# A change to a kernel

A Trainium2 kernel in raw Bass. Each change is traced through the code before it is run; then its result is given, and at the end why.

## The inputs

From the reference program:

~~~python
kernel_name = 'mk_gps_d1_gnn_r8_c30f04'
~~~

The reference program's inputs, by name, type and shape:

~~~text
x: float32 [1250, 512]
src: int32 [20000]
dst: int32 [20000]
L0_gnn_eps: float32 []
L0_gnn_W1: float32 [512, 1024]
L0_gnn_b1: float32 [1024]
L0_gnn_g1: float32 [1024]
L0_gnn_be1: float32 [1024]
L0_gnn_W2: float32 [1024, 512]
L0_gnn_b2: float32 [512]
L0_gnn_g2: float32 [512]
L0_gnn_be2: float32 [512]
L0_mix_Wq: float32 [512, 512]
L0_mix_bq: float32 [512]
L0_mix_Wk: float32 [512, 512]
L0_mix_bk: float32 [512]
L0_mix_Wv: float32 [512, 512]
L0_mix_bv: float32 [512]
L0_mix_Wp: float32 [512, 512]
L0_mix_bp: float32 [512]
L0_ffn_hash_proj: float32 [4, 512, 64]
L0_ffn_W1: float32 [64, 512, 256]
L0_ffn_W2: float32 [64, 256, 512]
~~~

## The kernel

This version passes the check below. Parts that the changes do not touch are left out, as marked.

~~~python
import concourse.bass as bass
from concourse import mybir
from contextlib import ExitStack
F32 = mybir.dt.float32
I32 = mybir.dt.int32
U32 = mybir.dt.uint32
BF16 = mybir.dt.bfloat16
F16 = mybir.dt.float16
F32R = mybir.dt.float32r
ALU = mybir.AluOpType
ACT = mybir.ActivationFunctionType
AX = mybir.AxisListType
N = 1250
NT = 10
D = 512
# ... lines 16 to 24 left out
NX, NY = 9, 6
CH = [(0, 418), (418, 416), (834, 416)]
NEXP = 64
CAP = 156
def rows(i):
    return min(128, N - 128 * i)
# ... lines 31 to 44 left out
def front_schedule():
# ... lines 46 to 65 left out
        xt = k - (3.0 if i else 1.5)
# ... lines 67 to 116 left out
    at(last + 0.3, "wide")
# ... lines 118 to 120 left out
        at(last + 4.3 + 2.6 * i, "pa", i)
    for t in range(8):
# ... lines 123 to 128 stand in the diff
        for b in banks:
            filled[b] += 1
        plan[key] = [(b, filled[b]) for b in banks]
    mix, nb = 0, 0
    for step in order:
        kind = step[0]
        if kind == "xt":
# ... lines 136 to 154 left out
        elif kind in ("flag", "z"):
            fill(step, 6 if kind == "flag" else (4, 5, 0)[step[1]])
        elif kind == "kvt":
            fill(step, 0)
        elif kind in ("m", "p"):
            fill(step, nb % 8)
            nb += 1
    for t in range(8):
# ... lines 163 to 177 stand in the diff
    for step in expert_order():
        r = step[1]
        fill(step, {"tr": 0, "up": 2, "down": 4, "hid": 6}[step[0]] + r % 2)
    return plan
def expert_order():
    order = [("tr", 0)]
# ... lines 184 to 190 left out
def gnn_mix_moe(nc, x_in, edg_in, chk_in, low_in, w1g, w2g, wqkvp, hp_in, vec_in, brow_in, cst_in, we_in, out):
    xn_d = nc.dram_tensor("xn_rows", [N, D], F32, kind="Internal").ap()
    xx_d = nc.dram_tensor("xx_rows", [N, D], F32, kind="Internal").ap()
    y_d = nc.dram_tensor("y_rows", [2 * N, D], F32, kind="Internal").ap()
    with ExitStack() as ctx:
        def sb(name, shape, dt=F32):
            return ctx.enter_context(nc.sbuf_tensor(name, shape, dt))
        def sem(name):
            return ctx.enter_context(nc.semaphore("s_" + name))
        mm, transpose = nc.tensor.matmul, nc.tensor.transpose
        V, A, G = nc.vector, nc.scalar, nc.gpsimd
# ... lines 202 to 206 left out
        BIG1 = sb("BIG1", [128, SPLIT])
        BIG2 = sb("BIG2", [128, END - SPLIT])
        def big(first, size):
            return BIG1[:, first:first + size] if first < SPLIT else BIG2[:, first - SPLIT:first - SPLIT + size]
# ... lines 211 to 215 left out
        XA = sb("XA", [128, NT, D])
        CST = sb("CST", [128, 743])
        VEC = sb("VEC", [128, 45])
        XG4 = sb("XG4", [128, D])
        KSUM = sb("KSUM", [128, D])
        KVB = sb("KVB", [128, 4, 128])
        KSB = sb("KSB", [128, 4, 128])
# ... lines 223 to 226 left out
        FLAGI = sb("FLAGI", [1, 4], I32)
        EST = sb("EST", [128, 4])
        DC = sb("DC", [128, 2])
        IC = sb("IC", [128, 2], I32)
        ST = sb("ST", [128, NT, 6])
        MV = sb("MV", [128, NT, 2])
        RR = sb("RR", [128, NT])
        NM = sb("NM", [128, NT])
# ... lines 235 to 241 left out
        TRIB = sb("TRIB", [128, 128], BF16)
        ONEB = sb("ONEB", [128, 128], BF16)
        TIDX = sb("TIDX", [128, 32], I32)
        SCIDX = sb("SCIDX", [128, 32], I32)
        PS = ctx.enter_context(nc.psum_tensor("PS", [128, 8, 512], F32))
        IDN = CST[:, 0:128]
        TRI = CST[:, 128:256]
        IOTA = CST[:, 256:544]
# ... lines 250 to 256 stand in the diff
        bv = VEC[:, 41:45]
        XT0, XN0, AT0, QT0, KK0, TM0, RW0, BR0, OH0 = 0, 10000, 20240, 27896, 32896, 34944, 36992, 41088, 42112
# ... lines 259 to 295 left out
        H2 = by(big(XT0, 5000), 4)
        HP = by(big(XT0 + 5000, 1024), 4)
        ZERO = KVB[:, :, :].rearrange("p r e -> p (r e)")
        XNF = XN
        GXW = big(TM0, 512)
        OHW = big(TM0 + 512, 256)
# ... lines 302 to 340 stand in the diff
        HT = TM2[:, 3, :].rearrange("p (s d) -> p s d", s=2)
        XTT = [a[:, :, :].rearrange("p r e -> p (r e)") for a in (KSB, KVB)]
        YS = [RB[:, 0:512], RB[:, 512:1024], *RT5[NX - 4:NX + NY - 6]]
# ... lines 344 to 349 left out
        order = front_schedule()
        plan = bank_plan(order)
        ro = expert_order()
        def at_of(key):
            return plan[key][0]
        full = [sem(f"full{b}") for b in range(8)]
        moved = [sem(f"moved{b}") for b in range(8)]
        sd_row = [sem(f"d_row{i}") for i in range(NT)]
        sd_edg, sd_cst, sd_vec, sd_brow, sd_w1, sd_hp, sd_w2, sd_yz, sd_out = (
            sem("d_" + n) for n in ("edg", "cst", "vec", "brow", "w1", "hp", "w2", "yz", "out"))
        sd_w = {n: sem("d_w" + n) for n in "kvqp"}
        sd_xxs = [sem(f"d_xxs{q}") for q in range(4)]
        sd_we = [sem(f"d_we{q}") for q in range(NR)]
        sd_xg = [sem(f"d_xg{q}") for q in range(NX)]
        sd_ys = [sem(f"d_ys{q}") for q in range(NY)]
        (s_pool, s_key, s_dif, s_oh, s_soa, s_sod, s_koh, s_st, s_sq, s_rr, s_xn, s_xh, s_xl, s_res0, s_kr, s_ke,
         s_phi, s_ksum, s_g, s_ope, s_qr, s_qe, s_q, s_atr, s_agg, s_hth, s_htl, s_qz, s_qzl,
         s_kvt, s_mh) = (
# ... lines 368 to 377 stand in the diff
        ra.update({n: fu[n] for n in ("idx", "row", "dve")})
        M2 = CAP - 64
        EX = big(20240, 2048)
        L2 = big(22288, 20 * M2).rearrange("p (a q) -> p a q", a=20)
        R2F = big(24336, 20 * NEXP).rearrange("p (a e) -> p a e", a=20)
        V2 = big(26384, NEXP)[0:M2, :]
# ... lines 384 to 386 left out
        IT, IS = big(26640, 1)[0:M2, :].bitcast(I32), big(26641, 1)[0:M2, :].bitcast(I32)
# ... lines 388 to 404 left out
        def tensor(pe):
# ... lines 406 to 409 left out
            def bank(key):
                b, use = at_of(key)
                if use > 1:
                    pe.wait_ge(moved[b], use - 1)
                return b, use
# ... lines 415 to 559 left out
            for t in range(8):
                for c, (o, w) in enumerate(CH):
                    b, use = bank(("h1", t, c))
                    if c == 0:
                        pe.wait_ge(s_w1s, t + 1)
                    if t == 0:
                        pe.wait_ge(s_htl, 4 * c + 4)
                    for k in range(4):
                        f = slice(128 * k, 128 * k + 128)
# ... lines 569 to 574 stand in the diff
                    for c, (o, w) in enumerate(CH):
                        b, use = at_of(("h2", t, c))
                        if ks[0] == 0:
                            pe.wait_ge(moved[b], use - 1)
                        for k in ks:
                            if t == 0 and c == 0:
                                pe.wait_ge(s_w2s, k + 1)
                                pe.wait_ge(s_h1s, k + 1)
                            ins = products(PS[:, b, 0:w], W2H[:, k, f], W2L[:, k, f], H1H[k][:, o:o + w], H1L[k][:, o:o + w],
# ... lines 584 to 631 stand in the diff
                mm(PS[:, b, 0:32], LQ[:, j, :], RPH[:, j, :], start=(j == 0), stop=False)
                ins = mm(PS[:, b, 0:32], LQ[:, j, :], RPL[:, j, :], start=False, stop=(j == 19))
            ins.then_inc(full[b], 1)
            b, use = at_of("most")
            pe.wait_ge(moved[b], use - 1)
            pe.wait_ge(s_most, 1)
            transpose(PS[0:1, b, 0:128], EST[:, 3:4], IDN).then_inc(full[b], 1)
            for step in ro:
# ... lines 640 to 642 left out
                if kind == "tr":
                    pe.wait_ge(sd_xg[r % NX], 16 * (r // NX + 1))
                    for k in range(4):
                        ins = transpose(PS[:, b, 128 * k:128 * k + 128], XG[r % NX][:, 128 * k:128 * k + 128], IDN)
                elif kind == "up":
# ... lines 648 to 652 left out
                    for k in range(4):
                        for j in range(2):
                            buf = ring[slot(2 * r + j)]
# ... lines 656 to 675 left out
        def vector(dve):
            done = [0]
            def link(ins):
                done[0] += 1
                ins.then_inc(s_link, 1)
                dve.wait_ge(s_link, done[0])
# ... lines 682 to 866 left out
            def norm(t, s, m, key, buf, gam, bet):
# ... lines 868 to 874 left out
                V.tensor_scalar(m[:, 2:3], m[:, 1:2], 1e-5, None, ALU.add).then_inc(s_nv, 1)
                dve.wait_ge(s_ns, t + 1)
# ... lines 877 to 879 left out
                V.tensor_tensor(m[:, 7:8], bet, m[:, 6:7], ALU.subtract).then_inc(s_nb, 1)
            for t in range(8):
                if t >= 2:
                    dve.wait_ge(s_relu, t - 1)
# ... lines 884 to 889 left out
                V.tensor_tensor(W2L[:, t, :], W2[:, t, :], W2Hf[:, t, :], ALU.subtract).then_inc(s_w2s, 1)
                for q in ([t - 1] if t else []) + ([7] if t == 7 else []):
                    for c, (o, w) in enumerate(CH):
# ... lines 893 to 999 stand in the diff
            dve.wait_ge(moved[b], use)
            V.tensor_copy(FLAGI[0:1, 1:2], FLAG[0:1, 1:2]).then_inc(s_res, 1)
# ... lines 1002 to 1015 left out
            most = dve.value_load(FLAGI[0:1, 1:2], min_val=0, max_val=2 * N)
# ... lines 1017 to 1024 left out
        def scalar(act):
# ... lines 1026 to 1033 left out
            for step in order:
# ... lines 1035 to 1113 left out
                elif kind == "qzh":
# ... lines 1115 to 1117 left out
                    A.copy(QZH[:, r, o:o + w], QT[:, r, o:o + w]).then_inc(s_qz, 1)
                elif kind == "hth":
# ... lines 1120 to 1122 left out
                    A.copy(HTH[:, f, o:o + w], XT[:, f, o:o + w]).then_inc(s_hth, 1)
                elif kind == "mh":
                    r, (b, use) = step[1], at_of(("m", step[1]))
                    act.wait_ge(full[b], use)
                    A.copy(MH[:, r, :], PS[:, b, :]).then_inc(s_mh, 1)
                elif kind == "w1h":
                    t = step[1]
                    if t == 0:
                        act.wait_ge(sd_w1, 16)
                    A.copy(W1H[:, t, :], W1[:, t, :]).then_inc(s_w1h, 1)
            def norm(t, m, buf):
# ... lines 1134 to 1140 stand in the diff
                    act.wait_ge(full[b], use)
                    A.activation(H1[t][:, o:o + w], PS[:, b, 0:w], ACT.Identity, bias=b1[:, t:t + 1]).then_inc(moved[b], 1)
                norm(t, BMV[:, t % 2, :], H1[t])
                for q in ([t - 1] if t else []) + ([7] if t == 7 else []):
                    act.wait_ge(s_relu, q + 1)
# ... lines 1146 to 1148 left out
                    for c, (o, w) in enumerate(CH):
                        A.copy(H1H[q][:, o:o + w], H1[q][:, o:o + w]).then_inc(s_h1h, 1)
            for t in range(4):
                for c, (o, w) in enumerate(CH):
                    b, use = at_of(("h2", t, c))
# ... lines 1154 to 1179 stand in the diff
                if kind == "tr":
                    act.wait_ge(full[b], use)
# ... lines 1182 to 1189 stand in the diff
                    if r >= 2:
                        bh, uh = at_of(("hid", r - 2))
                        act.wait_ge(full[bh], uh)
                    A.activation(HG[:, s, :], PS[:, b, 0:256], ACT.Gelu).then_inc(moved[b], 1)
            end_of_experts(act)
            most = act.value_load(FLAGI[0:1, 1:2], min_val=0, max_val=2 * N)
# ... lines 1196 to 1203 left out
            act.wait_ge(sd_yz, 16 * 20)
            act.wait_ge(sd_out, 16 * NT)
        def gpsimd(pool):
            G.memset(MV[:, :, :], 1.0).then_inc(s_pool, 1)
            G.memset(big(AT0, 6390), 0.0)
            G.memset(EPS[:, :], 1e-5).then_inc(s_pool, 1)
            G.memset(ONEB[:, :], 1.0).then_inc(s_pool, 1)
            G.memset(KVB[:, 0, :], 1.0).then_inc(s_pool, 1)
            for step in order:
                kind = step[0]
                if kind == "phi":
# ... lines 1215 to 1217 left out
                    if i == 0:
                        G.tensor_copy(KSUM[:, :], u).then_inc(s_ksum, 1)
                    else:
                        pool.wait_ge(s_ksum, i)
                        G.tensor_tensor(KSUM[0:n, :], KSUM[0:n, :], u, ALU.add).then_inc(s_ksum, 1)
                elif kind == "wide":
                    pool.wait_ge(s_key, NKEY["flag"])
                    far = pool.value_load(FLAGI[0:1, 0:1], min_val=0, max_val=2000)
                    with pool.If(far >= WIN):
                        wide_pool(pool)
# ... lines 1228 to 1249 stand in the diff
            pool.wait_ge(moved[b], use)
            pool.wait_ge(sd_yz, 16 * 20)
            for r in range(32):
                if r + NX < 32:
# ... lines 1254 to 1260 left out
            most = pool.value_load(FLAGI[0:1, 1:2], min_val=0, max_val=2 * N)
# ... lines 1262 to 1314 left out
            def link(ins):
                n[0] += 1
                ins.then_inc(ra["dve"], 1)
                eng.wait_ge(ra["dve"], n[0])
# ... lines 1319 to 1352 left out
        def wide_pool(eng):
            eng.wait_ge(ra["s"], 16 * NT)
            with eng.Fori(0, ET):
                eng.wait_ge(ra["idx"], 1)
                eng.sem_clear(ra["idx"])
                G.indirect_dma_start(out=GXW, out_offset=None, in_=xn_d[:, :],
                                     in_offset=bass.IndirectOffsetOnAxis(ap=IC[:, 0:1], axis=0)).then_inc(fu["xg"], 16)
# ... lines 1360 to 1385 left out
        def full_dve(eng):
            n = [0]
            def link(ins):
# ... lines 1389 to 1399 stand in the diff
            link(V.tensor_copy(V2, PS[0:M2, 0, 0:NEXP]))
            link(V.tensor_scalar(V3, V2, 1.0, -1.0, ALU.max, ALU.add))
            link(V.tensor_copy(T2, V3))
            link(V.tensor_scalar(T2, T2, 1, None, ALU.arith_shift_right))
            link(V.tensor_scalar(V3, V2, 0.5, 8192.0, ALU.is_lt, ALU.mult))
            link(V.scalar_tensor_tensor(V3, V2, -1.0, V3, ALU.add, ALU.add))
            link(V.tensor_copy(S2, V3))
            eng.sem_clear(fu["dve"])
            with eng.Fori(0, NEXP) as e:
# ... lines 1409 to 1415 left out
                V.tensor_copy(XTT[0][:, :].rearrange("p (k n) -> p k n", k=4)[:, :, 0:M2],
                              PS[:, 0, :].rearrange("p (k n) -> p k n", k=4)[:, :, 0:M2]).then_inc(fu["xc"], 1)
# ... lines 1418 to 1421 left out
        def full_pool(eng):
            with eng.Fori(0, NEXP):
                take(eng, "idx", 1)
                G.indirect_dma_start(out=XG[0][0:M2, :], out_offset=None, in_=xx_d[:, :],
                                     in_offset=bass.IndirectOffsetOnAxis(ap=IT, axis=0)).then_inc(fu["xg"], 16)
# ... lines 1427 to 1470 left out
def constants(np):
# ... lines 1472 to 1475 left out
    c[:, 256:544] = np.arange(288)[None, :]
    c[:, 544:672] = (p[:, None] // 64) == (p[None, :] // 64)
# ... lines 1478 to 1484 stand in the diff
            c[:, 702 + 2 * i + k] = v // 16 * 16
            c[:, 722 + 2 * i + k] = v % 16
    return c
def kernel(**inputs):
# ... lines 1489 to 1510 left out
    brow = np.concatenate([np.broadcast_to(g[k][None, :], (128, D)) for k in ("L0_mix_bk", "L0_mix_bp")],
                          axis=1)
# ... lines 1513 to 1524 left out
    ins, args = {}, []
# ... lines 1526 to 1533 left out
~~~

## The check

Each version is built for the chip and then run in the instruction-level simulator with its race detector on. The run must end, and the outputs must be finite and agree with the reference within bounds. A version can fail by a data race, a semaphore race, a deadlock, NaN or inf, wrong values, a read of memory that it has not written, or a refusal by the build. The simulator fills memory that was never written with NaN and refuses most reads of bytes that still belong to an earlier tile.

## Change 1, to the kernel above

~~~diff
--- before.py
+++ after.py
@@ -123,6 +123,24 @@
         at(last + 4.4 + 2.6 * t, "w1h", t)
         at(last + 5.4 + 2.6 * t, "w1l", t)
     return [step for _, _, step in sorted(due)]
+GROUPS = [(0, 4), (4, 8), (8, NT)]
+ARGMAX = [(0, 6), (6, NT)]
+STATS = [(0, 6), (6, NT)]
+def route_order():
+    order = [("lgp", 0), ("lgp", 1), ("lgp", 2)]
+    for i in range(6):
+        order += [("rt", i), ("lgt", i)] if i < 3 else [("lgp", i), ("lgt", i), ("rt", i)]
+        order += [("lgc", i), ("xac", i), ("sta", i)]
+    order += [("rv", 0), ("am", 0)]
+    for i in (6, 7):
+        order += [("rt", i), ("xac", i)]
+    for i in range(6, NT):
+        order += [("lgp", i), ("lgt", i), ("lgc", i)]
+    order += [("rs", 0), ("sta", 6), ("sta", 7), ("am", 1)] + [("nrm", i) for i in range(4)]
+    for i in (8, 9):
+        order += [("rt", i), ("xac", i)]
+    order += [("pick",), ("nrm", 4), ("nrm", 5), ("sta", 8), ("sta", 9), ("rv", 1), ("rs", 1)]
+    return order + [("nrm", i) for i in range(6, NT)]
 def bank_plan(order):
     filled, plan = [0] * 8, {}
     def fill(key, *banks):
@@ -163,15 +181,16 @@
         for c in range(3):
             fill(("h1", t, c), nb % 8)
             nb += 1
+    keys = []
     for t in range(4):
-        for c in range(3):
-            fill(("h2", t, c), nb % 8)
-            nb += 1
-    for i in range(-2, NT + 3):
-        for key, q in (("rt", i + 2), ("rc", i - 2), ("rb", i - 1)):
-            if 0 <= q < NT:
-                fill((key, q), nb % 8)
-                nb += 1
+        keys += [("h2", t, c) for c in range(3)]
+        keys += [("xat", t - 1, g) for g in range(3)] if t else []
+        keys += ["hpm"] if t == 1 else []
+    keys += [("xat", 3, g) for g in range(3)]
+    keys += [({"lgp": "lg", "rt": "rt"}[step[0]], step[1]) for step in route_order() if step[0] in ("lgp", "rt")]
+    for key in keys:
+        fill(key, nb % 8)
+        nb += 1
     for key in ("below0", "below1", "slots", "most"):
         fill(key, nb % 8)
         nb += 1
@@ -250,7 +269,6 @@
         BD = CST[:, 544:672]
         VAL = CST[:, 672:682]
         AID = CST[:, 682:702]
-        AHI, ALO = CST[:, 702:722], CST[:, 722:742]
         ONE = CST[:, 742:743]
         b1, g1, be1 = VEC[:, 0:8], VEC[:, 8:16], VEC[:, 16:24]
         b2, g2, be2, bq = VEC[:, 24:28], VEC[:, 28:32], VEC[:, 32:36], VEC[:, 36:40]
@@ -302,39 +320,37 @@
         IOTAW = IOTA[:, 0:250]
         TM2 = by(big(40720, 2048), 4)
         RB = big(42768, 1152)
-        MX = RB[:, 0:320].rearrange("p (i h e) -> p i h e", i=NT, h=4)
-        MI = RB[:, 320:640].bitcast(U32).rearrange("p (i h e) -> p i h e", i=NT, h=4)
-        LG = RB[:, 640:1152].rearrange("p (s n) -> p s n", s=2)
-        XX = [TM2[:, 0, :], TM2[:, 1, :], XG4[:, :], KSB[:, :, :].rearrange("p r e -> p (r e)")]
+        XX = [TM2[:, 0, :], XG4[:, :], *(a[:, :, :].rearrange("p r e -> p (r e)") for a in (KSB, KVB))]
         RT = big(XT0, 4608)
-        S1 = big(18312, 1416)
+        LG = big(41232, 2560).rearrange("p (a e) -> p a e", a=4 * NT)
+        WIN1, WIN2 = (big(43792 + 160 * q, 160).rearrange("p (i a b) -> p i a b", i=NT, a=4) for q in range(2))
+        IOTB, REV = big(44112, 32).bitcast(BF16), big(44144, 32).bitcast(BF16)
+        AHL = big(44176, 20).bitcast(BF16)
+        AHI, ALO = AHL[:, 0:20], AHL[:, 20:40]
+        S1 = big(18312, 1928)
         off = [0]
         def scr(n):
             off[0] += n
             return S1[:, off[0] - n:off[0]]
-        SC8 = scr(80).rearrange("p (i e) -> p i e", i=NT)
-        T8 = scr(80).rearrange("p (i e) -> p i e", i=NT)
-        TI = scr(80).bitcast(U32).rearrange("p (i e) -> p i e", i=NT)
-        CAND = scr(40).rearrange("p (i h) -> p i h", i=NT)
-        TOP = scr(20).rearrange("p (i k) -> p i k", i=NT)
-        SEL = scr(20).rearrange("p (i k) -> p i k", i=NT)
-        SELI = scr(20).bitcast(I32)
-        ODD = scr(20)
-        PAIR = scr(20)
-        POS = scr(20).rearrange("p (i k) -> p i k", i=NT)
-        QP = scr(20)
+        IOTAQ = scr(64).bitcast(F16)
+        BEFORE = scr(16).rearrange("p (a b) -> p a b", a=4)
+        SAME = scr(20)
+        MX, IR, RANK = scr(40), scr(40), scr(40)
+        PICK = scr(80).rearrange("p (i k h) -> p i k h", i=NT, k=2)
+        REST = scr(20)
+        SEL = scr(10).bitcast(BF16)
+        SELI, ODDI = scr(20).bitcast(I32), scr(20).bitcast(I32)
+        ODD, SIGN, BASE, PAIR = scr(20), scr(20), scr(20), scr(20)
+        RAW, POSf, QS = scr(20), scr(20), scr(20)
+        QP = scr(10).bitcast(F16)
+        OHS = scr(320).bitcast(BF16).rearrange("p (i e) -> p i e", i=NT)
+        EQB = scr(768).bitcast(BF16).rearrange("p (a e) -> p a e", e=NEXP)
         OHE = RT[:, 0:640].bitcast(BF16).rearrange("p (i k e) -> p i k e", i=NT, k=2)
-        OHS = scr(320).bitcast(BF16).rearrange("p (i e) -> p i e", i=NT)
         PRD = RT[:, 640:1920].rearrange("p (i k e) -> p i k e", i=NT, k=2)
         LQ = RT[:, 1920:3200].bitcast(BF16).rearrange("p (a q) -> p a q", a=20)
-        RP = RT[:, 3200:3520].bitcast(BF16).rearrange("p (a r) -> p a r", a=20)
-        RPH = RT[:, 3520:3840].bitcast(BF16).rearrange("p (a r) -> p a r", a=20)
-        VIDX = RT[:, 3840:3904].rearrange("p (a r) -> p a r", a=2)
-        RPL = scr(320).bitcast(BF16).rearrange("p (a r) -> p a r", a=20)
-        SAME = scr(10).rearrange("p (i k) -> p i k", i=NT)
-        SELf = SEL.rearrange("p i k -> p (i k)")
-        POSf = POS.rearrange("p i k -> p (i k)")
-        EQ = T8.rearrange("p i (k h) -> p i k h", k=2)
+        RP, RPH, RPL = (RT[:, 3200 + 320 * q:3520 + 320 * q].bitcast(BF16).rearrange("p (a r) -> p a r", a=20)
+                        for q in range(3))
+        VIDX = RT[:, 4200:4264].rearrange("p (a r) -> p a r", a=2)
         RT5 = [RT[:, q:q + D] for q in range(0, 4608, D)]
         XG = [TM2[:, 0, :], TM2[:, 1, :], TM2[:, 2, :], XG4[:, :], *RT5[0:NX - 4]]
         HG = S1[:, 900:1412].rearrange("p (s d) -> p s d", s=2)
@@ -368,10 +384,10 @@
             sem(n) for n in ("pool", "key", "dif", "oh", "soa", "sod", "koh", "st", "sq", "rr", "xn", "xh", "xl", "res0",
                              "kr", "ke", "phi", "ksum", "g", "ope", "qr", "qe", "q", "atr",
                              "agg", "hth", "htl", "qz", "qzl", "kvt", "mh"))
-        (s_link, s_w1h, s_w1s, s_w2s, s_nv, s_ns, s_nb, s_relu, s_h1h, s_h1s, s_rb, s_rv, s_rs, s_xx, s_best, s_ohs, s_lq,
+        (s_link, s_w1h, s_w1s, s_w2s, s_nv, s_ns, s_nb, s_relu, s_h1h, s_h1s, s_rv, s_rs, s_nrm, s_nrm2, s_sel, s_par, s_lgz, s_ohs, s_lq,
          s_tidx, s_res, s_most) = (
-            sem(n) for n in ("link", "w1h", "w1s", "w2s", "nv", "ns", "nb", "relu", "h1h", "h1s", "rb", "rv", "rs", "xx",
-                             "best", "ohs", "lq", "tidx", "res", "most"))
+            sem(n) for n in ("link", "w1h", "w1s", "w2s", "nv", "ns", "nb", "relu", "h1h", "h1s", "rv", "rs", "nrm", "nrm2", "sel",
+                             "par", "lgz", "ohs", "lq", "tidx", "res", "most"))
         fu = {n: sem("fu_" + n) for n in
               ("load", "idx", "w", "row", "xt", "xc", "up", "gelu", "down", "yc", "sc", "xg", "ys", "hid", "dve", "tab", "end")}
         ra = {n: sem("ra_" + n) for n in ("one", "sum", "end", "x", "t", "u", "s")}
@@ -569,6 +585,14 @@
                         ins = products(PS[:, b, 0:w], W1H[:, t, f], W1L[:, t, f], HTH[:, k, o:o + w], HTL[:, k, o:o + w],
                                        k == 0, k == 3)
                     ins.then_inc(full[b], 1)
+            def rows_of_x(f):
+                pe.wait_ge(s_res0, NT)
+                for g, (a, e) in enumerate(GROUPS):
+                    b, use = bank(("xat", f, g))
+                    for i in range(a, e):
+                        ins = transpose(PS[:, b, 128 * (i - a):128 * (i - a) + rows(i)], XA[0:rows(i), i, 128 * f:128 * f + 128],
+                                        IDN[0:rows(i), 0:rows(i)])
+                    ins.then_inc(full[b], 1)
             for t in range(4):
                 f = slice(128 * t, 128 * t + 128)
                 for ks in (range(4), range(4, 8)):
@@ -584,48 +608,50 @@
                                            k == 0, k == 7)
                         if ks[0] == 4:
                             ins.then_inc(full[b], 1)
-            for i in range(-2, NT + 3):
-                if i + 2 < NT:
-                    q, n, (b, use) = i + 2, rows(i + 2), at_of(("rt", i + 2))
-                    pe.wait_ge(moved[b], use - 1)
+                if t:
+                    rows_of_x(t - 1)
+                if t == 1:
+                    pe.wait_ge(sd_hp, 16)
+                    pe.wait_ge(s_pool, 6)
+                    b, use = bank("hpm")
                     for k in range(4):
-                        if q == 0:
-                            pe.wait_ge(s_relu, 8 + k + 1)
-                        ins = transpose(PS[0:n, b, 128 * k:128 * k + 128], H2[:, k, 128 * q:128 * q + n], IDN)
+                        ins = mm(PS[:, b, 0:256], XG4[:, 0:128], HP[:, k, :], start=(k == 0), stop=(k == 3))
                     ins.then_inc(full[b], 1)
-                if 0 <= i - 2 < NT:
-                    q, n, (b, use) = i - 2, rows(i - 2), at_of(("rc", i - 2))
-                    xt = TM2[:, 2 + q % 2, :].rearrange("p (k n) -> p k n", k=4)
-                    bx, ux = at_of(("rb", q))
-                    pe.wait_ge(moved[bx], ux)
-                    if q == 0:
-                        pe.wait_ge(sd_hp, 16)
-                    pe.wait_ge(moved[b], use - 1)
+            rows_of_x(3)
+            for step in route_order():
+                kind = step[0]
+                if kind in ("lgp", "lgt"):
+                    i, n, g = step[1], rows(step[1]), step[1] // 4
+                    if kind == "lgp":
+                        b, use = bank(("lg", i))
+                        bh, uh = at_of("hpm")
+                        pe.wait_ge(moved[bh], uh)
+                    b, use = at_of(("lg", i))
+                    for t in range(3) if kind == "lgp" else (3,):
+                        bx, ux = at_of(("xat", t, g))
+                        pe.wait_ge(moved[bx], ux)
+                        ins = mm(PS[0:n, b, 0:256], H2[:, t, 128 * i:128 * i + n], HP[:, t, :], start=(t == 0), stop=(t == 3))
+                    if kind == "lgt":
+                        ins.then_inc(full[b], 1)
+                elif kind == "rt":
+                    i, n, (b, use) = step[1], rows(step[1]), bank(step)
                     for k in range(4):
-                        ins = mm(PS[0:n, b, 0:256], xt[:, k, 0:n], HP[:, k, :], start=(k == 0), stop=(k == 3))
-                    ins.then_inc(full[b], 1)
-                if 0 <= i - 1 < NT:
-                    q, n, (b, use) = i - 1, rows(i - 1), at_of(("rb", i - 1))
-                    pe.wait_ge(s_xx, q + 1)
-                    pe.wait_ge(moved[b], use - 1)
-                    for k in range(4):
-                        ins = transpose(PS[:, b, 128 * k:128 * k + n], XX[q % 4][0:n, 128 * k:128 * k + 128],
-                                        IDN[0:n, 0:n])
+                        ins = transpose(PS[0:n, b, 128 * k:128 * k + 128], H2[:, k, 128 * i:128 * i + n], IDN)
                     ins.then_inc(full[b], 1)
             pe.wait_ge(s_pool, 3)
             pe.wait_ge(s_ohs, 2)
-            for i in range(NT):
-                b, use = at_of(f"below{i // 5}")
-                o = 64 * (i % 5)
-                if i % 5 == 0:
-                    pe.wait_ge(moved[b], use - 1)
-                for j in range(i):
-                    mm(PS[:, b, o:o + 64], ONEB[:, :], OHS[:, j, :], start=(j == 0), stop=False)
-                ins = mm(PS[:, b, o:o + 64], TRIB[:, :], OHS[:, i, :], start=(i == 0), stop=True)
-                if i % 5 == 4:
-                    ins.then_inc(full[b], 1)
-            b, use = at_of("slots")
-            pe.wait_ge(moved[b], use - 1)
+            b, use = bank("below0")
+            mm(PS[:, b, 0:512], TRIB[:, :], OHS[:, 0:8, :], start=True, stop=False)
+            for q in range(1, 8):
+                ins = mm(PS[:, b, 64 * q:512], ONEB[:, :], OHS[:, 0:8 - q, :], start=False, stop=(q == 7))
+            ins.then_inc(full[b], 1)
+            b, use = bank("below1")
+            mm(PS[:, b, 0:128], TRIB[:, :], OHS[:, 8:10, :], start=True, stop=False)
+            for q in range(1, 9):
+                mm(PS[:, b, 0:128], ONEB[:, :], OHS[:, 8 - q:10 - q, :], start=False, stop=False)
+            mm(PS[:, b, 64:128], ONEB[:, :], OHS[:, 0, :], start=False, stop=True).then_inc(full[b], 1)
+            b, use = bank("slots")
+            pe.wait_ge(s_par, 6)
             for j in range(20):
                 if j % 10 == 0:
                     pe.wait_ge(s_lq, j // 10 + 1)
@@ -893,107 +919,121 @@
                         dve.wait_ge(s_h1h, 3 * q + c + 1)
                         ins = V.tensor_tensor(H1L[q][:, o:o + w], H1[q][:, o:o + w], H1Hf[q][:, o:o + w], ALU.subtract)
                     ins.then_inc(s_h1s, 1)
+            def add_x(f):
+                for g, (a, e) in enumerate(GROUPS):
+                    o, w = 128 * a, min(128 * e, N) - 128 * a
+                    b, use = at_of(("xat", f, g))
+                    dve.wait_ge(full[b], use)
+                    dve.wait_ge(s_relu, 9 + f if f < 3 else 12 + g)
+                    V.tensor_tensor(H2[:, f, o:o + w], H2[:, f, o:o + w], PS[:, b, 0:w], ALU.add).then_inc(moved[b], 1)
+            V.tensor_copy(TRIB[:, :], TRI).then_inc(s_ohs, 1)
+            V.tensor_copy(IOTB, IOTA[:, 0:64])
+            V.tensor_scalar(REV, IOTA[:, 0:64], -1.0, 64.0, ALU.mult, ALU.add)
+            V.tensor_copy(AHL, CST[:, 702:742])
+            V.tensor_copy(IOTAQ[:, 0:64], IOTA[:, 0:64])
+            V.tensor_scalar(IOTAQ[:, 64:128], IOTA[:, 64:128], -1.0, 63.0, ALU.mult, ALU.add)
+            V.tensor_tensor(BEFORE, IOTA[:, 0:4].unsqueeze(1).broadcast_to([128, 4, 4]),
+                            IOTA[:, 0:4].unsqueeze(2).broadcast_to([128, 4, 4]), ALU.is_lt)
+            link(V.memset(SAME, 0.0))
             for t in range(4):
                 if t >= 2:
                     dve.wait_ge(s_relu, 8 + t - 1)
                 norm(8 + t, t % 2, BMV[:, t % 2, :], ("h2", t), H2[:, t, :], g2[:, t:t + 1], be2[:, t:t + 1])
-            V.tensor_copy(TRIB[:, :], TRI).then_inc(s_ohs, 1)
-            link(V.memset(RB[:, 0:640], 0.0))
-            link(V.memset(MV[:, :, :], 1.0))
-            for i in range(-2, NT + 3):
-                a, d = 0 <= i < NT, 0 <= i - 3 < NT
-                if a:
-                    n, (b, use) = rows(i), at_of(("rt", i))
-                    if i == 0:
-                        dve.wait_ge(s_res0, NT)
+                if t:
+                    add_x(t - 1)
+                if t == 1:
+                    b, use = at_of("hpm")
                     dve.wait_ge(full[b], use)
-                    V.tensor_tensor(XA[0:n, i, :], PS[0:n, b, :], XA[0:n, i, :], ALU.add).then_inc(moved[b], 1)
-                if d:
-                    q, m = i - 3, rows(i - 3)
-                    l = [LG[0:m, q % 2, 64 * h:64 * h + 64] for h in range(4)]
-                    bl, ul = at_of(("rc", q))
-                    dve.wait_ge(moved[bl], ul)
-                    for h in range(4):
-                        ins = V.max(MX[0:m, q, h, :], l[h])
-                    ins.then_inc(s_rb, 1)
-                if a:
+                    V.tensor_tensor(HP, HP, PS[:, b, 0:256].unsqueeze(1).broadcast_to([128, 4, 256]),
+                                    ALU.subtract).then_inc(moved[b], 1)
+            V.memset(LG[96:128, 36:40, :], 0.0).then_inc(s_lgz, 1)
+            add_x(3)
+            def pick():
+                mx = MX.rearrange("p (i h) -> p i h", i=NT)
+                other = mx.unsqueeze(2).broadcast_to([128, NT, 4, 4])
+                own = mx.unsqueeze(3).broadcast_to([128, NT, 4, 4])
+                V.tensor_tensor(WIN1, other, own, ALU.is_ge)
+                link(V.tensor_tensor(WIN2, other, own, ALU.is_gt))
+                link(V.tensor_tensor(WIN1, WIN1, BEFORE.unsqueeze(1).broadcast_to([128, NT, 4, 4]), ALU.mult))
+                link(V.tensor_tensor(WIN1, WIN1, WIN2, ALU.max))
+                link(V.tensor_reduce(RANK.unsqueeze(2), WIN1.rearrange("p i a b -> p (i a) b"), AX.X, ALU.add))
+                link(V.tensor_tensor(PICK, RANK.rearrange("p (i h) -> p i h", i=NT).unsqueeze(2).broadcast_to([128, NT, 2, 4]),
+                                     IOTA[:, 0:2].unsqueeze(1).unsqueeze(3).broadcast_to([128, NT, 2, 4]), ALU.is_equal))
+                link(V.tensor_tensor(PICK, PICK, IR.rearrange("p (i h) -> p i h", i=NT).unsqueeze(2).broadcast_to([128, NT, 2, 4]),
+                                     ALU.mult))
+                link(V.tensor_reduce(REST.unsqueeze(2), PICK.rearrange("p i k h -> p (i k) h"), AX.X, ALU.add))
+                V.scalar_tensor_tensor(SEL.rearrange("p (i k) -> p i k", i=NT), REST.rearrange("p (i k) -> p i k", i=NT), -1.0,
+                                       VAL.unsqueeze(2).broadcast_to([128, NT, 2]), ALU.mult, ALU.add).then_inc(s_sel, 1)
+                dve.wait_ge(s_sel, 1)
+                b, use = at_of(("rt", NT - 1))
+                dve.wait_ge(full[b], use)
+                link(V.tensor_tensor(OHE, IOTB.unsqueeze(1).unsqueeze(1).broadcast_to([128, NT, 2, NEXP]),
+                                     SEL.rearrange("p (i k) -> p i k", i=NT).unsqueeze(3).broadcast_to([128, NT, 2, NEXP]),
+                                     ALU.is_equal))
+                V.tensor_tensor(OHS, OHE[:, :, 0, :], OHE[:, :, 1, :], ALU.add).then_inc(s_ohs, 1)
+                link(V.tensor_copy(SELI, SEL))
+                V.tensor_scalar(ODDI, SELI, 1, None, ALU.bitwise_and).then_inc(s_sel, 1)
+                dve.wait_ge(s_sel, 2)
+                V.tensor_scalar(SELI, SELI, 1, None, ALU.arith_shift_right).then_inc(s_sel, 1)
+                pairs = SEL.rearrange("p (i k) -> p i k", i=NT)
+                V.tensor_tensor(SAME.rearrange("p (i k) -> p i k", i=NT)[:, :, 1:2], pairs[:, :, 0:1], pairs[:, :, 1:2],
+                                ALU.is_equal).then_inc(s_sel, 1)
+                dve.wait_ge(s_sel, 3)
+                link(V.tensor_copy(PAIR, SELI))
+                V.tensor_tensor(RP, IOTA[:, 0:32].unsqueeze(1).broadcast_to([128, 20, 32]),
+                                PAIR.unsqueeze(2).broadcast_to([128, 20, 32]), ALU.is_equal).then_inc(s_sel, 1)
+            for step in route_order():
+                kind = step[0]
+                if kind == "am":
+                    a, e = ARGMAX[step[1]]
+                    m = slice(4 * a, 4 * e)
+                    b, use = at_of(("lg", e - 1))
                     dve.wait_ge(moved[b], use)
-                    V.bn_stats(ST[0:n, i, :], XA[0:n, i, :]).then_inc(s_st, 1)
-                if d:
-                    dve.wait_ge(s_rb, q + 1)
-                    for h in range(2):
-                        V.max_index(MI[0:m, q, h, :], MX[0:m, q, h, :], l[h])
-                if a:
-                    dve.wait_ge(s_st, NT + i + 1)
-                    link(V.bn_aggr(MV[0:n, i, :], ST[0:n, i, :]))
-                if d:
-                    V.max_index(MI[0:m, q, 2, :], MX[0:m, q, 2, :], l[2])
-                if a:
-                    V.tensor_scalar(RR[:, i:i + 1], MV[:, i, 1:2], 1e-5, None, ALU.add).then_inc(s_rv, 1)
-                if d:
-                    V.max_index(MI[0:m, q, 3, :], MX[0:m, q, 3, :], l[3]).then_inc(s_best, 1)
-                if 0 <= i - 1 < NT:
-                    q, n = i - 1, rows(i - 1)
-                    dve.wait_ge(s_rs, q + 1)
-                    link(V.reciprocal(RR[:, q:q + 1], RR[:, q:q + 1]))
-                    if q >= 4:
-                        bx, ux = at_of(("rb", q - 4))
-                        dve.wait_ge(full[bx], ux)
-                        dve.wait_ge(sd_xxs[q % 4], 16 * (q // 4))
-                    V.tensor_scalar(XX[q % 4][0:n, :], XA[0:n, q, :], MV[0:n, q, 0:1], RR[0:n, q:q + 1], ALU.subtract,
-                                    ALU.mult).then_inc(s_xx, 1)
-            dve.wait_ge(s_best, NT)
-            link(V.memset(SC8[:, :, 4:8], -3.0e38))
-            link(V.tensor_copy(SC8[:, :, 0:4], MX[:, :, :, 0]))
-            link(V.tensor_copy(CAND, MI[:, :, :, 0]))
-            for i in range(NT):
-                ins = V.max(T8[:, i, :], SC8[:, i, :])
-            link(ins)
-            for i in range(NT):
-                ins = V.max_index(TI[:, i, :], T8[:, i, :], SC8[:, i, :])
-            link(ins)
-            link(V.tensor_copy(TOP, TI[:, :, 0:2]))
-            link(V.tensor_tensor(EQ, IOTA[:, 0:4].unsqueeze(1).unsqueeze(1).broadcast_to([128, NT, 2, 4]),
-                                 TOP.unsqueeze(3).broadcast_to([128, NT, 2, 4]), ALU.is_equal))
-            link(V.tensor_tensor(EQ, EQ, CAND.unsqueeze(2).broadcast_to([128, NT, 2, 4]), ALU.mult))
-            link(V.tensor_reduce(SELf.unsqueeze(2), EQ.rearrange("p i k h -> p (i k) h"), AX.X, ALU.add))
-            link(V.scalar_tensor_tensor(SEL, VAL.unsqueeze(2).broadcast_to([128, NT, 2]), -1000.0, SEL, ALU.mult, ALU.add))
-            link(V.tensor_tensor(OHE, IOTA[:, 0:NEXP].unsqueeze(1).unsqueeze(1).broadcast_to([128, NT, 2, NEXP]),
-                                 SEL.unsqueeze(3).broadcast_to([128, NT, 2, NEXP]), ALU.is_equal))
-            V.tensor_tensor(OHS, OHE[:, :, 0, :], OHE[:, :, 1, :], ALU.add).then_inc(s_ohs, 1)
-            link(V.tensor_copy(SELI, SELf))
-            link(V.tensor_scalar(PAIR.bitcast(I32), SELI, 1, None, ALU.arith_shift_right))
-            link(V.tensor_copy(PAIR, PAIR.bitcast(I32)))
-            link(V.tensor_tensor(RP, IOTA[:, 0:32].unsqueeze(1).broadcast_to([128, 20, 32]),
-                                 PAIR.unsqueeze(2).broadcast_to([128, 20, 32]), ALU.is_equal))
-            V.tensor_scalar(ODD.bitcast(I32), SELI, 1, None, ALU.bitwise_and)
-            link(V.tensor_tensor(RPH, RP, AHI.unsqueeze(2).broadcast_to([128, 20, 32]), ALU.mult))
-            link(V.tensor_copy(ODD, ODD.bitcast(I32)))
-            link(V.tensor_tensor(RPL, RP, ALO.unsqueeze(2).broadcast_to([128, 20, 32]), ALU.mult))
-            link(V.tensor_tensor(SAME, SEL[:, :, 0:1], SEL[:, :, 1:2], ALU.is_equal))
-            for h in range(2):
-                b, use = at_of(f"below{h}")
-                hs = slice(5 * h, 5 * h + 5)
-                before = PS[:, b, 0:320].rearrange("p (i e) -> p i e", i=5).unsqueeze(2).broadcast_to([128, 5, 2, NEXP])
+                    wide = [128, 4 * (e - a), NEXP]
+                    link(V.tensor_reduce(MX[:, m].unsqueeze(2), LG[:, m, :], AX.X, ALU.max))
+                    eq = EQB[:, 0:4 * (e - a), :]
+                    link(V.tensor_tensor(eq, LG[:, m, :], MX[:, m].unsqueeze(2).broadcast_to(wide), ALU.is_equal))
+                    link(V.tensor_tensor(eq, eq, REV.unsqueeze(1).broadcast_to(wide), ALU.mult))
+                    link(V.tensor_reduce(IR[:, m].unsqueeze(2), eq, AX.X, ALU.max))
+                elif kind == "sta":
+                    i, n, (b, use) = step[1], rows(step[1]), at_of(("rt", step[1]))
+                    dve.wait_ge(moved[b], use)
+                    link(V.bn_stats(ST[0:n, i, :], XA[0:n, i, :]))
+                    V.bn_aggr(MV[0:n, i, :], ST[0:n, i, :]).then_inc(s_st, 1)
+                elif kind == "rv":
+                    a, e = STATS[step[1]]
+                    dve.wait_ge(s_st, NT + e)
+                    V.tensor_scalar(RR[:, a:e], MV[:, a:e, 1], 1e-5, None, ALU.add).then_inc(s_rv, 1)
+                elif kind == "rs":
+                    a, e = STATS[step[1]]
+                    dve.wait_ge(s_rs, step[1] + 1)
+                    link(V.reciprocal(RR[:, a:e], RR[:, a:e]))
+                    V.scalar_tensor_tensor(NM[:, a:e], MV[:, a:e, 0], -1.0, RR[:, a:e], ALU.mult, ALU.mult).then_inc(s_nrm, 1)
+                elif kind == "pick":
+                    pick()
+            for q, (i, e) in enumerate(((0, 8), (8, NT))):
+                b, use = at_of(f"below{q}")
+                before = PS[:, b, 0:64 * (e - i)].rearrange("p (i e) -> p i e", e=NEXP).unsqueeze(2).broadcast_to(
+                    [128, e - i, 2, NEXP])
                 dve.wait_ge(full[b], use)
-                V.tensor_tensor(PRD[:, hs, :, :], OHE[:, hs, :, :], before, ALU.mult).then_inc(moved[b], 1)
+                V.tensor_tensor(PRD[:, i:e, :, :], OHE[:, i:e, :, :], before, ALU.mult).then_inc(moved[b], 1)
                 dve.wait_ge(moved[b], use)
-            link(V.tensor_reduce(POSf.unsqueeze(2), PRD.rearrange("p i k e -> p (i k) e"), AX.X, ALU.add))
-            link(V.tensor_tensor(POS[:, :, 1:2], POS[:, :, 1:2], SAME, ALU.add))
-            link(V.scalar_tensor_tensor(QP, ODD, 64.0, POSf, ALU.mult, ALU.add))
-            link(V.tensor_scalar(ODD, POSf, 64.0, 1000.0, ALU.is_ge, ALU.mult))
-            link(V.tensor_tensor(QP, QP, ODD, ALU.add))
+            link(V.tensor_reduce(RAW.unsqueeze(2), PRD.rearrange("p i k e -> p (i k) e"), AX.X, ALU.add))
+            dve.wait_ge(s_par, 4)
+            link(V.tensor_tensor(QS, RAW, SIGN, ALU.mult))
+            link(V.tensor_tensor(QP, QS, BASE, ALU.add))
             for h in range(2):
                 hs = slice(10 * h, 10 * h + 10)
-                V.tensor_tensor(LQ[:, hs, :], IOTA[:, 0:128].unsqueeze(1).broadcast_to([128, 10, 128]),
+                V.tensor_tensor(LQ[:, hs, :], IOTAQ.unsqueeze(1).broadcast_to([128, 10, 128]),
                                 QP[:, hs].unsqueeze(2).broadcast_to([128, 10, 128]), ALU.is_equal).then_inc(s_lq, 1)
+            link(V.tensor_tensor(POSf, RAW, SAME, ALU.add))
+            V.tensor_reduce(EST[:, 3:4], POSf, AX.X, ALU.max).then_inc(s_most, 1)
             b, use = at_of("slots")
             dve.wait_ge(full[b], use)
-            link(V.tensor_scalar(TIDX[:, :], PS[:, b, 0:32], 1.0, -1.0, ALU.max, ALU.add))
-            V.tensor_scalar(TIDX[:, :], TIDX[:, :], 1, None, ALU.arith_shift_right).then_inc(s_tidx, 1)
             link(V.tensor_scalar(VIDX[:, 1, :], PS[:, b, 0:32], 0.5, 8192.0, ALU.is_lt, ALU.mult))
             V.scalar_tensor_tensor(SCIDX[:, :], PS[:, b, 0:32], -1.0, VIDX[:, 1, :], ALU.add, ALU.add).then_inc(moved[b], 1)
-            V.tensor_reduce(EST[:, 3:4], POSf, AX.X, ALU.max).then_inc(s_most, 1)
+            dve.wait_ge(moved[b], use)
+            V.tensor_scalar(TIDX[:, :], SCIDX[:, :], 1, None, ALU.arith_shift_right).then_inc(s_tidx, 1)
             b, use = at_of("most")
             dve.wait_ge(full[b], use)
             V.tensor_reduce(FLAG[0:1, 1:2], PS[0:1, b, 0:128], AX.X, ALU.max).then_inc(moved[b], 1)
@@ -1134,7 +1174,9 @@
                 act.wait_ge(s_nv, t + 1)
                 A.activation(m[:, 3:4], m[:, 2:3], ACT.Sqrt).then_inc(s_ns, 1)
                 act.wait_ge(s_nb, t + 1)
-                A.activation(buf, buf, ACT.Relu, bias=m[:, 7:8], scale=m[:, 5:6]).then_inc(s_relu, 1)
+                for a, e in GROUPS if t == 11 else [(0, NT)]:
+                    part = buf[:, 128 * a:min(128 * e, N)]
+                    A.activation(part, part, ACT.Relu, bias=m[:, 7:8], scale=m[:, 5:6]).then_inc(s_relu, 1)
             for t in range(8):
                 for c, (o, w) in enumerate(CH):
                     b, use = at_of(("h1", t, c))
@@ -1154,26 +1196,33 @@
                     act.wait_ge(full[b], use)
                     A.activation(H2[:, t, o:o + w], PS[:, b, 0:w], ACT.Identity, bias=b2[:, t:t + 1]).then_inc(moved[b], 1)
                 norm(8 + t, BMV[:, t % 2, :], H2[:, t, :])
-            for i in range(-2, NT + 3):
-                if 0 <= i - 2 < NT:
-                    q, n, (b, use) = i - 2, rows(i - 2), at_of(("rc", i - 2))
+            for step in route_order():
+                kind = step[0]
+                if kind == "lgc":
+                    i, n, (b, use) = step[1], rows(step[1]), at_of(("lg", step[1]))
+                    if i == NT - 1:
+                        act.wait_ge(s_lgz, 1)
                     act.wait_ge(full[b], use)
-                    if q >= 2:
-                        act.wait_ge(s_best, q - 1)
-                    A.copy(LG[0:n, q % 2, :], PS[0:n, b, 0:256]).then_inc(moved[b], 1)
-                if 0 <= i < NT:
-                    act.wait_ge(s_rv, i + 1)
-                    A.activation(RR[:, i:i + 1], RR[:, i:i + 1], ACT.Sqrt).then_inc(s_rs, 1)
-                if 0 <= i - 1 < NT:
-                    q, n, (b, use) = i - 1, rows(i - 1), at_of(("rb", i - 1))
-                    xt = TM2[:, 2 + q % 2, :].rearrange("p (k n) -> p k n", k=4)
-                    act.wait_ge(s_xx, q + 1)
-                    act.dma_start(xx_d[128 * q:128 * q + n, :], XX[q % 4][0:n, :]).then_inc(sd_xxs[q % 4], 16)
+                    A.copy(LG[0:n, 4 * i:4 * i + 4, :].rearrange("p h e -> p (h e)"), PS[0:n, b, 0:256]).then_inc(moved[b], 1)
+                elif kind == "xac":
+                    i, n, (b, use) = step[1], rows(step[1]), at_of(("rt", step[1]))
                     act.wait_ge(full[b], use)
-                    if q >= 2:
-                        bc, uc = at_of(("rc", q - 2))
-                        act.wait_ge(full[bc], uc)
-                    A.copy(xt[:, :, 0:n], PS[:, b, :].rearrange("p (k n) -> p k n", k=4)[:, :, 0:n]).then_inc(moved[b], 1)
+                    A.copy(XA[0:n, i, :], PS[0:n, b, :]).then_inc(moved[b], 1)
+                elif kind == "rs":
+                    a, e = STATS[step[1]]
+                    act.wait_ge(s_rv, step[1] + 1)
+                    A.activation(RR[:, a:e], RR[:, a:e], ACT.Sqrt).then_inc(s_rs, 1)
+                elif kind == "nrm":
+                    i, n = step[1], rows(step[1])
+                    if i == 0:
+                        act.wait_ge(sd_yz, 16 * 20)
+                    act.wait_ge(s_nrm, 1 + (i >= STATS[0][1]))
+                    if i >= 4:
+                        act.wait_ge(sd_xxs[i % 4], 16 * (i // 4))
+                    A.activation(XX[i % 4][0:n, :], XA[0:n, i, :], ACT.Identity, bias=NM[0:n, i:i + 1],
+                                 scale=RR[0:n, i:i + 1]).then_inc(s_nrm2, 1)
+                    act.wait_ge(s_nrm2, i + 1)
+                    act.dma_start(xx_d[128 * i:128 * i + n, :], XX[i % 4][0:n, :]).then_inc(sd_xxs[i % 4], 16)
             for step in ro:
                 kind, r, (b, use) = step[0], step[1], at_of(step)
                 s = r % 2
@@ -1182,8 +1231,6 @@
                     if r >= 2:
                         bu, uu = at_of(("up", r - 2))
                         act.wait_ge(full[bu], uu)
-                    else:
-                        act.wait_ge(sd_yz, 16 * 20)
                     A.copy(XTT[s][:, :], PS[:, b, :]).then_inc(moved[b], 1)
                 elif kind == "up":
                     act.wait_ge(full[b], use)
@@ -1228,22 +1275,35 @@
             b, use = at_of(("m", 3))
             pool.wait_ge(full[b], use)
             G.memset(ZERO, 0.0).then_inc(s_pool, 1)
+            G.memset(XG4[:, 0:128], 1.0 / D).then_inc(s_pool, 1)
             def gather_pair(r):
                 G.indirect_dma_start(out=XG[r % NX], out_offset=None, in_=xx_d[:, :],
-                                     in_offset=bass.IndirectOffsetOnAxis(ap=TIDX[:, r:r + 1], axis=0)
-                                     ).then_inc(sd_xg[r % NX], 16)
+                                     in_offset=bass.IndirectOffsetOnAxis(ap=TIDX[:, r:r + 1], axis=0),
+                                     bounds_check=N - 1, oob_is_err=False).then_inc(sd_xg[r % NX], 16)
             def scatter_pair(r):
                 b, use = at_of(("down", r))
                 pool.wait_ge(moved[b], use)
                 G.indirect_dma_start(out=y_d[:, :], out_offset=bass.IndirectOffsetOnAxis(ap=SCIDX[:, r:r + 1], axis=0),
                                      in_=YS[r % NY], in_offset=None, bounds_check=2 * N - 1,
                                      oob_is_err=False).then_inc(sd_ys[r % NY], 16)
+            step = [0]
+            def chain(ins):
+                step[0] += 1
+                ins.then_inc(s_par, 1)
+                pool.wait_ge(s_par, step[0])
+            pool.wait_ge(s_sel, 4)
+            chain(G.tensor_copy(ODD, ODDI))
+            chain(G.tensor_scalar(SIGN, ODD, -2.0, 1.0, ALU.mult, ALU.add))
+            chain(G.tensor_tensor(BASE, SAME, SIGN, ALU.mult))
+            chain(G.tensor_tensor(BASE, BASE, ODD, ALU.subtract))
+            pool.wait_ge(s_sel, 5)
+            chain(G.tensor_tensor(RPH, RP, AHI.unsqueeze(2).broadcast_to([128, 20, 32]), ALU.mult))
+            chain(G.tensor_tensor(RPL, RP, ALO.unsqueeze(2).broadcast_to([128, 20, 32]), ALU.mult))
             pool.wait_ge(s_tidx, 1)
             for sm, value in stored(sd_xxs, NT - 1, 4):
                 pool.wait_ge(sm, value)
-            for key in (("rc", NT - 1), ("rt", NT - 1), "slots"):
-                b, use = at_of(key)
-                pool.wait_ge(full[b], use)
+            b, use = at_of("slots")
+            pool.wait_ge(full[b], use)
             for r in range(NX):
                 gather_pair(r)
             b, use = at_of("slots")
@@ -1389,11 +1449,11 @@
                 n[0] += 1
                 ins.then_inc(fu["dve"], 1)
                 eng.wait_ge(fu["dve"], n[0])
-            link(V.tensor_scalar(QP, POSf, -64.0, None, ALU.add))
+            link(V.tensor_scalar(QS, POSf, -64.0, None, ALU.add))
             link(V.tensor_tensor(L2, IOTA[:, 0:M2].unsqueeze(1).broadcast_to([128, 20, M2]),
-                                 QP.unsqueeze(2).broadcast_to([128, 20, M2]), ALU.is_equal))
+                                 QS.unsqueeze(2).broadcast_to([128, 20, M2]), ALU.is_equal))
             link(V.tensor_tensor(R2F, IOTA[:, 0:NEXP].unsqueeze(1).broadcast_to([128, 20, NEXP]),
-                                 SELf.unsqueeze(2).broadcast_to([128, 20, NEXP]), ALU.is_equal))
+                                 SEL.unsqueeze(2).broadcast_to([128, 20, NEXP]), ALU.is_equal))
             link(V.tensor_tensor(R2F, R2F, AID.unsqueeze(2).broadcast_to([128, 20, NEXP]), ALU.mult))
             V.memset(DC[:, 0:1], 0.0).then_inc(fu["tab"], 1)
             take(eng, "up", 1)
@@ -1478,7 +1538,7 @@
     c[:, 742] = 1
     c[:, 743:871] = p[:, None] % 32 == 16 * (p[None, :] // 64)
     for i in range(NT):
-        c[:, 672 + i] = (128 * i + p) >= N
+        c[:, 672 + i] = 64 - 1000 * ((128 * i + p) >= N)
         for k in range(2):
             v = 2 * (128 * i + p) + k + 1
             c[:, 682 + 2 * i + k] = v
~~~

### Trace

1. Hunks in order.
 - `GROUPS`, `ARGMAX`, `STATS` and `route_order` are new; `bank_plan` gains keys `xat`, `hpm`, `lg` and drops `rc`, `rb`.
 - `AHI/ALO` move to a bf16 copy. New views: `LG` 41232..43792, `WIN1/WIN2` to 44112, `IOTB/REV/AHL` to 44196, `S1` 18312..20240, `RP/RPH/RPL`, `VIDX`, `XX`.
 - Semaphores: `s_nrm, s_nrm2, s_sel, s_par, s_lgz` come; `s_rb, s_xx, s_best` go.
 - PE: `rows_of_x`, `hpm`, `lgp/lgt`, `rt`, wide `below` matmuls, a wait on `s_par`.
 - DVE: `add_x`, early constants, batched argmax, `pick`, statistics, slot code.
 - ACT: a split last Relu, `lgc`, `xac`, `rs`, `nrm`; the `sd_yz` wait moves.
 - Pool: `XG4` memset, bounded gather, the `chain` steps.
 - The full path uses `QS` and `SEL`; constant `VAL` becomes 64 or -936.

2. Scratch sums. `scr`: 64+16+20=100, three 40s 220, `PICK` 300, `REST` 320, `SEL` 330, two ints 370, four 20s 450, three 20s 510, `QP` 520, `OHS` 840, `EQB` 1608, under 1928. `EQB` is 1536 bf16, so 24 rows of 64; `am 0` needs 4*6=24 and `am 1` 16. `HG` at 900..1412 lies only on `EQB`, which is dead by then. `LG` is 40*64=2560. `RPL` ends at 4160, before `VIDX` at 4200.

3. Do the early constants overwrite live data? `IOTAQ`, `BEFORE` and `SAME` at 18312.. and `IOTB`..`AHL` at 44112..44196 are written before the h2 norms, after DVE's last `H1L` subtraction. The layouts of H1, H1H, H1L, W2 and the ring, and `END`, are left out. Nothing printed shows a collision.

4. Banks. Take h2(0,0) as index 0. The keys run h2 0, h2 1, xat0, `hpm` 9, h2 2, xat1, h2 3 at 16..18, xat2 19..21, xat3 22..24, lg0..2 25..27, rt0..2 28..30, lg3 31, rt3 32, lg4 33, rt4 34, lg5 35, rt5..7 36..38, lg6..9 39..42, rt8 43, rt9 44, below0 45. PE issues in that order. lg0 needs index 17 moved (ACT h2 copy); rt8 needs lg5 moved (`lgc`); rt9 needs rt5 (`xac 5`); below0 needs rt6 (`xac 6`). Each is issued by ACT earlier than anything that depends on the new fill.

5. Can ACT and DVE block each other? ACT: `lgc 9`, `rs 0`, `nrm 0..3`, `xac 8,9`, `nrm 4,5`, `rs 1`. DVE: `rv 0`, `am 0`, `rs 0`, `sta 6,7`, `am 1`, `pick`. `rs 0` on DVE waits `s_rs` 1, and ACT gives it after `lgc 9`, which needs PE only. `nrm 0` waits `s_nrm` 1, from DVE before `am 1`. `pick` waits full rt9, which PE reaches with `xac 5`. `nrm 6` waits `s_nrm` 2, given after `rv 1`. No cycle.

6. Counts. The first eight norms give `s_relu` 8; t=8 gives 9, and t=11 gives 12, 13, 14. `add_x(0)` waits 9, `add_x(2)` 11, `add_x(3)` 12+g. `s_st`: NT+6 after `sta 5`, NT+10 after `sta 9`, matching `rv`. `s_pool` in print: MV 1, EPS 2, ONEB 3, KVB 4, ZERO 5, XG4 6, and PE waits 6. `s_par` is chained to 6; DVE waits 4 for SIGN and BASE, PE 6 for RPL.

7. Residual into H2. Group 2 holds 128+98=226 columns and `w` = 1250-1024 = 226. H2 gains XA transposed, then `rt` transposes back and ACT overwrites XA after `full`, which comes later on PE than every XA transpose. The Trainium skill's "TensorE: Matmul & The Clock Gate" says matmuls start and complete in program order, so that write is ordered.

8. Logits from unnormalised x. `XG4[:,0:128]` is 1/512, so `hpm` holds the column mean of HP in every partition; HP minus it makes x·HP' equal to (x-mean)·HP. The missing 1/std is positive per row, so argmax and head order stay. Near ties could move by rounding only. `lgp` waits `moved[hpm]`; flag `start` is at t=0 only and each lg has its bank to itself while its group is open, so the group opened early keeps its bits.

9. Rows past 98 of tile 9. `LG[96:128,36:40]` is zeroed and `lgc 9` waits `s_lgz`, then writes 0:98. The MV memset on DVE is gone; Pool's initial `G.memset(MV..., 1.0)` still covers those rows, as both statistics passes write `0:n`. All-equal logits give IR=64, and VAL-64 = -1000, exact in bf16 (125*8). No expert matches.

10. `pick`. `other` is indexed by b, `own` by a; rank(a) counts greater heads plus equal ones with b<a. PICK keeps 64-e; SEL = 64-(64-e) = e. EQ times REV takes the lowest index on ties. OHE overwrites H2 bytes: full rt9 is waited, and lgt9 precedes rt9 on PE.

11. Slots. Even expert: QP = RAW+SAME, matched on IOTAQ 0..63. Odd: -RAW-SAME-1, matched on 63-64-pos. Position 64 gives 64 or -65, neither in the table. fp16 is exact to 2048; larger values match nothing. In below0, block j gets TRIB·OHS[j] plus OHS[j-1]..OHS[0]; in below1, block 8 gets 7..0 and block 9 gets 8..1 and the extra OHS[0]. The first matmul covers every column later added to.

12. Does the bounded gather leave unwritten rows? An empty slot gives SCIDX 8191, TIDX 4095, over 1249, so it is dropped and XG keeps old bytes. XG[0] holds xx, XG[1..2] LG rows written on all partitions, XG4 xx, RT5[0..4] OHE, PRD and LQ over 0..2560. All are written and finite, and the scatter drops those tokens. Valid v≤2500 gives TIDX≤1249.

13. Overwrites by gathers. Pool waits `s_tidx` (DVE past LG, OHE, PRD), all xx stores, and full slots (PE past LQ, H2). Removing the rc and rt waits loses nothing, since slots follows them on PE. KVB as XX[3] is guarded by `sd_yz` at nrm 0, which also precedes `tr`.

14. Operands: Pool touches SBUF only; each DVE instruction has at most one PSUM tensor; reductions end in fp32. DVE reads after writes are linked or waited. `AHL` precedes many waited DVE completions before Pool reads it.

15. No fault follows from the printed lines. The riskiest access is the bounded gather's stale rows feeding the identity transpose; the full writes of LG, OHE, PRD and LQ close it. What remains is the unseen layout of step 3 and the unseen issue point of the HP load. The forecast is a pass.

Verdict before the run: it passes the check (chance of passing: 75 in 100).

### Result

The version failed with a data race.

~~~text
RaceCondition: Single-core race (core 0)
READ(BIG1) without proper synchronization with prior op WRITE(BIG1) which is DVE instruction #659, but this READ is only synchronized with DVE instructions through #656.
Prior Instruction I-4458 : DVE TensorTensor wait:S[s_relu]>=12 out=[dt.float32@BIG1_set+3750:[[20240, 128], [1, 512]]] in=[dt.float32@BIG1_set+3750:[[20240, 128], [1, 512]], dt.float32@PS_set+2048:[[4096, 128], [1, 512]]] op=AluOpType.add  update:S[s_moved4]++1
Current Instruction I-6995 :  PE Matmult out=[dt.float32@PS_set+1408:[[4096, 128], [1, 128]]] in=[dt.float32@CST_set:[[743, 128], [1, 128]], dt.float32@BIG1_set+3750:[[20240, 128], [1, 128]]] start_tensor_calc=True stop_tensor_calc=True is_transpose=True tile_size=(128, 128) tile_position=(0, 0)  update:S[s_full2]++1
  F
~~~

## Trying a fix

The write is `add_x(3)` for group 0: offset 3750 is 3*1250, so `H2[:, 3, 0:512]`, after `s_relu` 12, with its increment on `moved[4]`. The read is transpose k=3 of `rt` 0: output 1408 is bank 2 plus 384, increment on `full[2]`. Taking h2(0,0) as bank 6 puts `xat(3,0)` in bank 4 and `rt` 0 in bank 2, whose earlier fill `xat(2,1)` likely explains the 656. `route_order` puts `rt` 0 before `lgt` 0, yet only `lgt` waits for slice 3; `lgp` waits for slices 0 to 2. Each `rt` has to await its group's last addition. Later `rt` steps are covered by an earlier `lgt` of their group. A wait in the `rt` branch keeps the order and covers every tile.

~~~diff
--- before.py
+++ after.py
@@ -636,4 +636,6 @@
                 elif kind == "rt":
                     i, n, (b, use) = step[1], rows(step[1]), bank(step)
+                    bx, ux = at_of(("xat", 3, i // 4))
+                    pe.wait_ge(moved[bx], ux)
                     for k in range(4):
                         ins = transpose(PS[0:n, b, 128 * k:128 * k + 128], H2[:, k, 128 * i:128 * i + n], IDN)
~~~

`rt` 0 now starts after the `xat(3,0)` addition, and slices 0 to 2 of each group are already awaited by `lgp`. No deadlock follows: `add_x(3)` needs only the `rows_of_x(3)` fills and ACT's Relu parts, all issued earlier. Later increments of the same bank's `moved` are ordered after the counted ones. No count or space changes. The left-out layout around `LG` and the early constants, and the left-out HP load, could still hide a second fault. Chance of passing: 77 in 100.

The patched version passed the check.

The run confirms that the missing wait was the one fault the check found; it does not show the patched version on a chip. The patch cures it. Nine of the ten waits repeat what an earlier `lgt` of the group awaited. At `rt 0`, the k=0..2 transposes lose their overlap with the group 0 addition; waiting at k=3 alone, or placing `lgt 0` before `rt 0` in `route_order`, would also close it.

## Why change 1 failed

A read of bytes that another engine writes must be ordered after the last write, by a wait of its own or by an earlier wait that already implies it, since the engines synchronise only through semaphores (the Trainium skill's "The Big Picture"). Before the change, `pe.wait_ge(s_relu, 8 + k + 1)` gave that wait, the Relu being H2's last writer.

A chip could be harmed too (not run), depending on timing: the PE could transpose H2 before the residual, or before the Relu, and ACT would copy that result into XA.

The trace in hindsight. Step 7 went wrong. It says "then `rt` transposes back and ACT overwrites XA after `full`", and checks only that XA is not overwritten early. That the H2 columns being transposed were complete was assumed. Step 8 notes only that `lgp` waits `moved[hpm]`, and no step lists who waits for `add_x(3)`.

Going through the order tile by tile would have shown it. From `lgt 0` on, `rt 1` and `rt 2` are covered; from i=3 to 5 `lgt` precedes `rt`; `lgt 4` covers `rt 6` and `rt 7`, and `lgt 8` covers `rt 8` and `rt 9`. So only `rt 0` is bare.

Step 4 counted the bank waits for `lg0`, `rt8`, `rt9` and `below0`, but not for `rt 0`, where it reaches only `xat(2,1)`. Step 5 says that `lgc 9` "needs PE only", which is false: it also waits for `s_lgz` from DVE, and the `lgt 9` before it waits for DVE's `add_x(3)`. Both are issued on DVE before its route steps, so no deadlock comes of it, but the step passed over the very addition that `rt 0` needed. Step 15's "No fault follows" falls with this; the unseen places it named were not the trouble.

To carry over. When a new step order replaces a loop, take the first trip of each consumer on each separately written part (here each group) and find, for every slice it reads, what orders it after the last writer; here the removed `s_relu` wait and the late `lgt` wait left `rt 0` without one for k=3.
